# A change to a kernel

A Trainium2 kernel in raw Bass. Each change is traced through the code before it is run; then its result is given, and at the end why.

## The inputs

From the reference program:

~~~python
kernel_name = 'mk_conv_preact_d2_conv_nhwc384_e450c2'
_drawn_inputs = setup_inputs
def setup_inputs(seed: int = 0):
    np.random.seed(seed)
    _w = jnp.asarray
    def _rec_inputs():
        import jax
        import jax.numpy as jnp
        _gk = jax.random.key(seed)
        x = 0.0001064 + 1 * jax.random.normal(jax.random.fold_in(_gk, 1), (2, 256, 256, 384), jnp.float32)
        return x
    x = _rec_inputs()
    def _L0_conv_setup():
        import jax, jax.numpy as jnp
        import numpy as np
        WINDOW = (1, 5, 20)
        FILL = 1.0
        def box_sum(x, axis, w):
            if w == 1:
                return x
            lo = w // 2
            hi = w - lo - 1
            xm = jnp.moveaxis(x, axis, -1)
            shp = xm.shape
            xr = xm.reshape(-1, 1, shp[-1])
            k = jnp.ones((1, 1, w), x.dtype)
            y = jax.lax.conv_general_dilated(xr, k, window_strides=(1,), padding=[(lo, hi)])
            return jnp.moveaxis(y.reshape(shp), -1, axis)
        key = jax.random.key(seed)
        x = jax.random.normal(key, (2, 256, 256, 384), dtype=jnp.float32)
        return {'x': x}
    _L0_conv_all = _L0_conv_setup()
    _L0_conv_in = {k: v for k, v in _L0_conv_all.items() if k in ()}
    del _L0_conv_all
    def _L1_conv_setup():
        import jax, jax.numpy as jnp
        import numpy as np
        WINDOW = (1, 5, 20)
        FILL = 1.0
        def box_sum(x, axis, w):
            if w == 1:
                return x
            lo = w // 2
            hi = w - lo - 1
            xm = jnp.moveaxis(x, axis, -1)
            shp = xm.shape
            xr = xm.reshape(-1, 1, shp[-1])
            k = jnp.ones((1, 1, w), x.dtype)
            y = jax.lax.conv_general_dilated(xr, k, window_strides=(1,), padding=[(lo, hi)])
            return jnp.moveaxis(y.reshape(shp), -1, axis)
        key = jax.random.key(seed)
        x = jax.random.normal(key, (2, 256, 256, 384), dtype=jnp.float32)
        return {'x': x}
    _L1_conv_all = _L1_conv_setup()
    _L1_conv_in = {k: v for k, v in _L1_conv_all.items() if k in ()}
    del _L1_conv_all
    return {
        "x": x,
    }
def setup_inputs(seed=0):
    import zlib
    import numpy as np
    out = dict(_drawn_inputs(seed))
    spreads = {}
    factors = {}
    for name, (base, spread) in spreads.items():
        noise = np.random.default_rng([zlib.crc32(name.encode()), seed]).standard_normal(out[name].shape)
        drawn = base * np.exp(spread * noise) if base else spread * noise
        out[name] = jnp.asarray(drawn.astype(out[name].dtype))
    for name, factor in factors.items():
        out[name] = (out[name] * factor).astype(out[name].dtype)
    return out
~~~

## The kernel

This version passes the check below.

~~~python
from contextlib import ExitStack
import concourse.bass as bass
from concourse import mybir
from concourse.alu_op_type import AluOpType as ALU
F32 = mybir.dt.float32
ACT = mybir.ActivationFunctionType
P = 128
GROUPS = 32
EPS = 1e-5
W_BOX = 5
C_BOX = 20
C_LO = C_BOX // 2
C_HI = C_BOX - C_LO - 1
TILE_ROWS = 8
PAIRS = TILE_ROWS // 2
BODY = 2 * PAIRS
TINY = 2.0 ** -100
LN_SCALE = 2.0 ** 38
VAR_SCALE = 2.0 ** -40
LN2 = 0.6931471805599453
LN_TABLES = "natural_log_exp_and_others"
def similarity_layers_kernel(nc, x, out):
    B, H, W, C = x.shape
    HALVES = W // P
    KB = C // P
    CG = C // GROUPS
    SEGS = TILE_ROWS * HALVES
    PSEG = 2 * HALVES
    UNITS = 2 * KB
    TILES = H // TILE_ROWS
    NPAIR = H // 2
    LAYERS = 2
    PHASES = [(layer, b) for layer in range(LAYERS) for b in range(B)]
    NP_ = len(PHASES)
    assert W == 2 * P and C == 3 * P and TILES % 4 == 0 and B == 2 and TILES >= 8
    SPLIT = TILES // 2
    MID = SPLIT // 2
    UPFRONT = 2
    BESIDE = TILES - UPFRONT
    BESIDE_SPLIT = (SPLIT - UPFRONT) // 2
    BESIDE_END = BESIDE // 2
    REACH = W_BOX // 2
    WN = P + REACH
    HALF_COL = [0, P - REACH]
    c_span = [(max(0, P * k - C_HI), min(C, P * (k + 1) + C_LO)) for k in range(KB)]
    def tiles_of(t, b):
        return t[b].rearrange("h (j p) c -> p (h j) c", p=P)
    x1 = nc.dram_tensor("first_layer_out", x.shape, F32, kind="Internal").ap()
    source = [x, x1]
    target = [x1, out]
    with ExitStack() as ctx:
        def sb(name, shape, dt=F32):
            return ctx.enter_context(nc.sbuf_tensor(name, shape, dt))
        def sem(name):
            return ctx.enter_context(nc.semaphore(name))
        x_in = [sb(f"x_in{i}", [P, SEGS, C]) for i in range(2)]
        y_out = [sb(f"y_out{i}", [P, SEGS, C]) for i in range(2)]
        stat_tiles = [x_in[0], x_in[1], y_out[0], y_out[1]]
        centred = [sb(f"centred{i}", [P, PSEG, C]) for i in range(2)]
        square = [sb(f"square{i}", [P, PSEG, C]) for i in range(2)]
        sT = [sb(f"sT{i}", [P, KB, 2 * W]) for i in range(2)]
        tT = [sb(f"tT{i}", [P, KB, 2 * W]) for i in range(2)]
        recip = [sb(f"recip{i}", [P, PSEG, C]) for i in range(2)]
        newton = sb("newton", [P, PSEG, C])
        beside = sb("beside", [P, SEGS, C])
        out_stats = sb("out_stats", [P, GROUPS, SPLIT * 6])
        beside_stats = sb("beside_stats", [P, GROUPS, SPLIT * 6])
        lane_mv = [sb(f"lane_mv{b}", [P, 2, GROUPS, 2]) for b in range(B)]
        stat_tmp = sb("stat_tmp", [P, 5, GROUPS])
        stat_two = sb("stat_two", [P, 3, 2, GROUPS])
        rstd_row = sb("rstd_row", [P, C])
        mean_row = [sb(f"mean_row{i}", [P, C]) for i in range(2)]
        rstd_col = [sb(f"rstd_col{i}", [P, KB]) for i in range(NP_)]
        rvar_col = [sb(f"rvar_col{i}", [P, KB]) for i in range(NP_)]
        band_w = sb("band_w", [P, HALVES, WN])
        band_wc = sb("band_wc", [P, HALVES, WN])
        band_c = [sb(f"band_c{k}", [P, c_span[k][1] - c_span[k][0]]) for k in range(KB)]
        identity = sb("identity", [P, P])
        over_p = sb("over_p", [P, P])
        bias_ln = sb("bias_ln", [P, 1])
        bias_exp = sb("bias_exp", [P, 1])
        bias_var = sb("bias_var", [P, 1])
        bias_rstd = sb("bias_rstd", [P, 1])
        width_ps = [ctx.enter_context(nc.psum_tensor(f"width_ps{i}", [P, 2 * W], F32)) for i in range(3)]
        den_ps = [ctx.enter_context(nc.psum_tensor(f"den_ps{i}", [P, 512], F32)) for i in range(3)]
        num_ps = [ctx.enter_context(nc.psum_tensor(f"num_ps{i}", [P, 512], F32)) for i in range(2)]
        in_landed = [sem(f"in_landed{i}") for i in range(4)]
        out_landed = [sem(f"out_landed{i}") for i in range(2)]
        ones_set = sem("ones_set")
        bands_cut = sem("bands_cut")
        bands_ready = sem("bands_ready")
        constants_ready = sem("constants_ready")
        pool_chain = sem("pool_chain")
        beside_landed = sem("beside_landed")
        beside_done = sem("beside_done")
        tile_measured = sem("tile_measured")
        rows_centred = sem("rows_centred")
        rows_squared = sem("rows_squared")
        width_done = sem("width_done")
        width_taken = sem("width_taken")
        den_done = sem("den_done")
        num_done = sem("num_done")
        log_done = sem("log_done")
        recip_done = sem("recip_done")
        den_used = sem("den_used")
        num_used = sem("num_used")
        ratio_done = sem("ratio_done")
        rows_out = sem("rows_out")
        stats_done = sem("stats_done")
        dve_chain = sem("dve_chain")
        means_asked = sem("means_asked")
        means_given = sem("means_given")
        log_asked = sem("log_asked")
        log_given = sem("log_given")
        mean_ready = sem("mean_ready")
        params_ready = sem("params_ready")
        def pairs_before(ph):
            return ph * NPAIR
        def in_phase(ph, p):
            return (ph + 1, p - NPAIR) if isinstance(p, int) and p >= NPAIR else (ph, p)
        def is_opening(ph, p, n):
            return ph == 0 and isinstance(p, int) and p < n
        def looped(eng, n, body, peeled, cuts=()):
            calls = {at: call for at, call in cuts}
            starts = sorted({0, n} | set(calls) | {p for p in peeled} | {p + 1 for p in peeled if p + 1 < n})
            for lo, hi in zip(starts, starts[1:]):
                if calls.get(lo) is not None:
                    calls[lo]()
                if lo in peeled:
                    body(lo, lo)
                elif hi > lo:
                    with eng.Fori(lo, hi) as i:
                        body(i, lo)
        def finish_pair(ph):
            return BESIDE_END * BODY if ph == 0 else BODY
        chunk = GROUPS // PAIRS
        with nc.Block() as block:
            @block.sync
            def _(sp):
                view = tiles_of(x, 0)
                def measure_loads(i, lo):
                    for s in range(4):
                        if lo > 0:
                            sp.wait_ge(tile_measured, i * 4 + s - 3)
                        sp.dma_start(stat_tiles[s][:], view[:, bass.ds((i * 4 + s) * SEGS, SEGS), :]
                                     ).then_inc(in_landed[s], 16)
                looped(sp, TILES // 4, measure_loads, [0])
                for s in range(2):
                    sp.wait_ge(tile_measured, TILES - 3 + s)
                    sp.dma_start(x_in[s][:], tiles_of(x, 0)[:, s * SEGS:(s + 1) * SEGS, :]
                                 ).then_inc(in_landed[s], 16)
                def load_beside(n):
                    sp.dma_start(beside[:], tiles_of(x, 1)[:, bass.ds((UPFRONT + n) * SEGS, SEGS), :]
                                 ).then_inc(beside_landed, 16)
                for s in range(UPFRONT):
                    sp.wait_ge(tile_measured, TILES - 1 + s)
                    sp.dma_start(y_out[s][:], tiles_of(x, 1)[:, s * SEGS:(s + 1) * SEGS, :]
                                 ).then_inc(in_landed[2 + s], 16)
                    if s == 0:
                        load_beside(0)
                sp.wait_ge(beside_done, 3)
                load_beside(1)
                for ph, (layer, b) in enumerate(PHASES):
                    src = tiles_of(source[layer], b)
                    dst = tiles_of(target[layer], b)
                    bodies = TILES // 2
                    def move_tiles(i, lo):
                        last = lo == bodies - 1
                        for s in range(2):
                            m = i * 2 + s
                            if last and s == 1 and ph == NP_ - 1:
                                for g in range(PAIRS):
                                    sp.wait_ge(rows_out, pairs_before(ph) + m * PAIRS + g + 1)
                                    sp.dma_start(dst[:, m * SEGS + g * PSEG:m * SEGS + (g + 1) * PSEG, :],
                                                 y_out[1][:, g * PSEG:(g + 1) * PSEG, :]
                                                 ).then_inc(out_landed[1], 16)
                                continue
                            sp.wait_ge(rows_out, pairs_before(ph) + (m + 1) * PAIRS)
                            if not last:
                                sp.dma_start(x_in[s][:], src[:, bass.ds((m + 2) * SEGS, SEGS), :]
                                             ).then_inc(in_landed[s], 16)
                            elif ph + 1 < NP_:
                                nl, nb = PHASES[ph + 1]
                                if nl > 0:
                                    for o in range(2):
                                        sp.wait_ge(out_landed[o], 16 * (TILES // 2) * (nb + 1))
                                sp.dma_start(x_in[s][:], tiles_of(source[nl], nb)[:, s * SEGS:(s + 1) * SEGS, :]
                                             ).then_inc(in_landed[s], 16)
                            sp.dma_start(dst[:, bass.ds(m * SEGS, SEGS), :], y_out[s][:]
                                         ).then_inc(out_landed[s], 16)
                            if ph == 0 and lo < BESIDE_END - 1:
                                sp.wait_ge(beside_done, (m + 2) * 3)
                                load_beside(m + 2)
                    looped(sp, bodies, move_tiles, [bodies - 1], [(BESIDE_END - 1, None)] if ph == 0 else [])
                for s in range(2):
                    sp.wait_ge(out_landed[s], 16 * ((TILES // 2) * NP_ + s * (PAIRS - 1)))
            def loads_before(ph):
                return TILES // 4 + ph * (TILES // 2)
            @block.gpsimd
            def _(pool):
                pool.wait_ge(ones_set, 1)
                cuts = 0
                for j in range(HALVES):
                    for band in (band_w, band_wc):
                        off = HALF_COL[j] - P * j
                        nc.gpsimd.affine_select(out=band[:, j, :], in_=band[:, j, :], compare_op=ALU.is_ge, fill=0.0,
                                                base=off + REACH, pattern=[[1, WN]], channel_multiplier=-1
                                                ).then_inc(pool_chain, 1)
                        cuts += 1
                        pool.wait_ge(pool_chain, cuts)
                        nc.gpsimd.affine_select(out=band[:, j, :], in_=band[:, j, :], compare_op=ALU.is_ge, fill=0.0,
                                                base=REACH - off, pattern=[[-1, WN]], channel_multiplier=1
                                                ).then_inc(bands_cut, 1)
                for k in range(KB):
                    lo, hi = c_span[k]
                    n = hi - lo
                    nc.gpsimd.affine_select(out=band_c[k][:], in_=band_c[k][:], compare_op=ALU.is_ge, fill=0.0,
                                            base=lo - P * k + C_HI, pattern=[[1, n]], channel_multiplier=-1
                                            ).then_inc(pool_chain, 1)
                    cuts += 1
                    pool.wait_ge(pool_chain, cuts)
                    nc.gpsimd.affine_select(out=band_c[k][:], in_=band_c[k][:], compare_op=ALU.is_ge, fill=0.0,
                                            base=P * k + C_LO - lo, pattern=[[-1, n]], channel_multiplier=1
                                            ).then_inc(bands_cut, 1)
                nc.gpsimd.affine_select(out=identity[:], in_=identity[:], compare_op=ALU.is_equal, fill=0.0, base=0,
                                        pattern=[[1, P]], channel_multiplier=-1).then_inc(bands_cut, 1)
                def centre(ph, p, i, e):
                    slot, g = e // PAIRS, e % PAIRS
                    if isinstance(p, int) and p == 0:
                        pool.wait_ge(mean_ready, ph + 1)
                    if g == 0:
                        pool.wait_ge(in_landed[slot], (loads_before(ph) + i + 1) * 16)
                    if not (ph == 0 and isinstance(p, int) and p < 2):
                        pool.wait_ge(width_done, (ph * NPAIR + p - 1) * UNITS)
                    nc.gpsimd.tensor_tensor(centred[e % 2][:], x_in[slot][:, g * PSEG:(g + 1) * PSEG, :],
                                            mean_row[ph % 2][:].unsqueeze(1).to_broadcast([P, PSEG, C]),
                                            ALU.subtract).then_inc(rows_centred, 1)
                def add_ratio(ph, p, i, e):
                    slot, g = e // PAIRS, e % PAIRS
                    pool.wait_ge(ratio_done, ph * NPAIR + p + 1)
                    nc.gpsimd.tensor_tensor(y_out[slot][:, g * PSEG:(g + 1) * PSEG, :],
                                            x_in[slot][:, g * PSEG:(g + 1) * PSEG, :],
                                            y_out[slot][:, g * PSEG:(g + 1) * PSEG, :],
                                            ALU.subtract).then_inc(rows_out, 1)
                centre(0, 0, 0, 0)
                centre(0, 1, 0, 1)
                for ph in range(NP_):
                    def tiles(i, lo):
                        first, last = lo == 0, lo == NPAIR // BODY - 1
                        for e in range(BODY):
                            p = i * BODY + e
                            if last and e + 2 >= BODY:
                                if ph + 1 < NP_:
                                    centre(ph + 1, e + 2 - BODY, 0, e + 2 - BODY)
                            else:
                                centre(ph, p + 2, i + (e + 2) // BODY, (e + 2) % BODY)
                            if e > 0:
                                add_ratio(ph, p - 1, i, e - 1)
                            elif not first:
                                add_ratio(ph, p - 1, i - 1, BODY - 1)
                            elif ph > 0:
                                add_ratio(ph - 1, NPAIR - 1, TILES // 2 - 1, BODY - 1)
                    looped(pool, NPAIR // BODY, tiles, [0, NPAIR // BODY - 1])
                add_ratio(NP_ - 1, NPAIR - 1, TILES // 2 - 1, BODY - 1)
            @block.scalar
            def _(act):
                act.preload_act_table_set(LN_TABLES)
                act.wait_ge(constants_ready, 1)
                def finish_logs(ph):
                    n = ph + 1
                    act.wait_ge(log_asked, n)
                    nc.scalar.activation(stat_tmp[:, 3, :], stat_tmp[:, 2, :], ACT.Ln, bias=bias_var[:],
                                         scale=VAR_SCALE).then_inc(log_given, 1)
                    act.wait_ge(log_given, 2 * n - 1)
                    nc.scalar.activation(stat_tmp[:, 4, :], stat_tmp[:, 3, :], ACT.Exp, bias=bias_rstd[:],
                                         scale=-0.5).then_inc(log_given, 1)
                def squares(ph, p, par, half):
                    if half == 0:
                        act.wait_ge(rows_centred, ph * NPAIR + p + 1)
                        if not is_opening(ph, p, 2):
                            act.wait_ge(width_done, (ph * NPAIR + p - 1) * UNITS)
                    h = slice(half * 2, half * 2 + 2)
                    nc.scalar.activation(square[par][:, h, :], centred[par][:, h, :], ACT.Square
                                         ).then_inc(rows_squared, 1)
                def take(ph, p, par, k, is_t):
                    u = 2 * k + is_t
                    if u == 0:
                        if isinstance(p, int) and p == 0:
                            act.wait_ge(params_ready, ph + 1)
                        if not is_opening(ph, p, 2):
                            act.wait_ge(num_done, (ph * NPAIR + p - 1) * PSEG)
                    act.wait_ge(width_done, (ph * NPAIR + p) * UNITS + u + 1)
                    src = width_ps[u % 3][:]
                    if is_t:
                        nc.scalar.activation(tT[par][:, k, :], src, ACT.Copy, scale=rvar_col[ph][:, k:k + 1]
                                             ).then_inc(width_taken, 1)
                    else:
                        nc.scalar.activation(sT[par][:, k, :], src, ACT.Square, scale=rstd_col[ph][:, k:k + 1]
                                             ).then_inc(width_taken, 1)
                def invert(ph, p, par, i):
                    base = ph * NPAIR
                    if i == 0 and not is_opening(ph, p, 2):
                        act.wait_ge(ratio_done, base + p - 1)
                    act.wait_ge(den_done, (base + p) * PSEG + i + 1)
                    nc.scalar.activation(recip[par][:, i, :], den_ps[i % 3][:, 0:C], ACT.Ln, bias=bias_ln[:],
                                         scale=LN_SCALE).then_inc(log_done, 1)
                    act.wait_ge(log_done, (base + p) * PSEG + i + 1)
                    nc.scalar.activation(recip[par][:, i, :], recip[par][:, i, :], ACT.Exp, bias=bias_exp[:],
                                         scale=-1.0).then_inc(recip_done, 1)
                def step(ph, p, par):
                    (ph1, p1), (ph2, p2) = in_phase(ph, p + 1), in_phase(ph, p + 2)
                    for what in ("S0", "L0", "T0", "L1", "S1", "Q0", "T1", "L2", "Q1", "S2", "T2", "L3"):
                        n = int(what[1])
                        if what[0] == "L":
                            invert(ph, p, par, n)
                        elif what[0] == "Q":
                            if ph2 < NP_:
                                squares(ph2, p2, par, n)
                        elif ph1 < NP_:
                            take(ph1, p1, 1 - par, n, int(what[0] == "T"))
                finish_logs(0)
                for p in range(2):
                    for half in range(2):
                        squares(0, p, p, half)
                for k in range(KB):
                    take(0, 0, 0, k, 0)
                    take(0, 0, 0, k, 1)
                for ph in range(NP_):
                    def pairs(i, lo):
                        step(ph, i * 2, 0)
                        step(ph, i * 2 + 1, 1)
                    looped(act, NPAIR // 2, pairs, [0, NPAIR // 2 - 1],
                           [(finish_pair(ph) // 2, lambda: finish_logs(ph + 1))] if ph + 1 < NP_ else [])
            @block.tensor
            def _(pe):
                pe.wait_ge(bands_ready, 1)
                pe.wait_ge(constants_ready, 1)
                def finish_part(ph, part):
                    pe.wait_ge(means_asked, 3 * ph + part)
                    if part < 3:
                        for half in range(2):
                            last = nc.tensor.matmul(num_ps[part - 1][:, 0:GROUPS], over_p[:],
                                                    stat_two[:, 2 * (part - 1), half, :],
                                                    start=(half == 0), stop=(half == 1))
                    else:
                        for k in range(KB):
                            last = nc.tensor.transpose(den_ps[2][:, P * k:P * (k + 1)],
                                                       rstd_row[:, P * k:P * (k + 1)], identity[:])
                    last.then_inc(means_given, 1)
                def width_unit(ph, p, par, k, is_t):
                    u = 2 * k + is_t
                    if u == 0:
                        pe.wait_ge(rows_centred, ph * NPAIR + p + 1)
                    if u == 1:
                        pe.wait_ge(rows_squared, (ph * NPAIR + p + 1) * 2)
                    if not (is_opening(ph, p, 1) and u < 3):
                        pe.wait_ge(width_taken, (ph * NPAIR + p) * UNITS + u - 2)
                    data = square[par] if is_t else centred[par]
                    band = band_wc if is_t else band_w
                    bank = width_ps[u % 3]
                    for r in range(2):
                        for j in range(HALVES):
                            at = r * W + HALF_COL[j]
                            last = nc.tensor.matmul(bank[:, at:at + WN], data[:, r * 2 + j, P * k:P * (k + 1)],
                                                    band[:, j, :], start=(r == 0 and j == 0),
                                                    stop=(r == 1 and j == 1), skip_group_check=True)
                    last.then_inc(width_done, 1)
                def channel_unit(ph, p, par, i, is_num):
                    seg = (ph * NPAIR + p) * PSEG + i
                    if i == 0 and not is_num:
                        pe.wait_ge(width_taken, (ph * NPAIR + p + 1) * UNITS)
                    if is_num:
                        bank, data = num_ps[i % 2], sT[par]
                        if not (is_opening(ph, p, 1) and i < 2):
                            pe.wait_ge(num_used, seg - 1)
                    else:
                        bank, data = den_ps[i % 3], tT[par]
                        if not (is_opening(ph, p, 1) and i < 3):
                            pe.wait_ge(den_used, seg if i == 0 else seg - 2 if i == 3 else seg - 3)
                    at = (i // 2) * W + (i % 2) * P
                    for k in range(KB):
                        lo, hi = c_span[k]
                        last = nc.tensor.matmul(bank[:, lo:hi], data[:, k, at:at + P], band_c[k][:],
                                                start=(k == 0), stop=(k == KB - 1), skip_group_check=True)
                    last.then_inc(num_done if is_num else den_done, 1)
                def step(ph, p, par):
                    ph1, p1 = in_phase(ph, p + 1)
                    finishing = ph + 1 < NP_ and isinstance(p, int) and p == finish_pair(ph)
                    for what in ("S0", "F1", "D0", "F2", "T0", "D1", "S1", "F3", "N0", "T1", "D2", "S2", "N1", "T2",
                                 "D3", "N2", "N3"):
                        n = int(what[1])
                        if what[0] == "F":
                            if finishing:
                                finish_part(ph + 1, n)
                        elif what[0] in "DN":
                            if what == "D2" and finishing:
                                pe.wait_ge(params_ready, ph + 2)
                            channel_unit(ph, p, par, n, what[0] == "N")
                        elif ph1 < NP_:
                            width_unit(ph1, p1, 1 - par, n, int(what[0] == "T"))
                for part in (1, 2, 3):
                    finish_part(0, part)
                pe.wait_ge(params_ready, 1)
                for k in range(KB):
                    width_unit(0, 0, 0, k, 0)
                    width_unit(0, 0, 0, k, 1)
                for ph in range(NP_):
                    def pairs(i, lo):
                        step(ph, i * 2, 0)
                        step(ph, i * 2 + 1, 1)
                    looped(pe, NPAIR // 2, pairs,
                           [0, NPAIR // 2 - 1] + ([finish_pair(ph) // 2] if ph + 1 < NP_ else []))
            @block.vector
            def _(dve):
                links = [0]
                def link(instruction):
                    links[0] += 1
                    instruction.then_inc(dve_chain, 1)
                    dve.wait_ge(dve_chain, links[0])
                for j in range(HALVES):
                    nc.vector.memset(band_w[:, j, :], 1.0)
                    nc.vector.memset(band_wc[:, j, :], float(W_BOX))
                for k in range(KB):
                    nc.vector.memset(band_c[k][:], 1.0)
                nc.vector.memset(identity[:], 1.0).then_inc(ones_set, 1)
                nc.vector.memset(over_p[:], 0.5 / P)
                nc.vector.memset(bias_ln[:], TINY * LN_SCALE)
                nc.vector.memset(bias_exp[:], LN2 * 38)
                nc.vector.memset(bias_var[:], EPS * VAR_SCALE)
                nc.vector.memset(bias_rstd[:], -LN2 * 20).then_inc(constants_ready, 1)
                def measure(tile, groups, stats, column):
                    for g in groups:
                        last = nc.vector.bn_stats(stats[:, g, bass.ds(column * 6, 6)],
                                                  tile[:, :, CG * g:CG * (g + 1)])
                    return last
                def lane_totals(b, half, groups, stats):
                    for g in groups:
                        last = nc.vector.bn_aggr(lane_mv[b][:, half, g, :], stats[:, g, :])
                    link(last)
                for half in range(2):
                    with dve.Fori(0, SPLIT // 4) as i:
                        for s in range(4):
                            dve.wait_ge(in_landed[s], (half * (SPLIT // 4) + i + 1) * 16)
                            measure(stat_tiles[s], range(GROUPS), out_stats, i * 4 + s).then_inc(tile_measured, 1)
                    dve.wait_ge(tile_measured, (half + 1) * SPLIT)
                    lane_totals(0, half, range(GROUPS), out_stats)
                dve.wait_ge(bands_cut, 2 * HALVES + KB + 1)
                for d in range(REACH):
                    for j, col in ((0, d), (1, WN - 1 - d)):
                        last = nc.vector.tensor_scalar(band_wc[:, j, col:col + 1], band_w[:, j, col:col + 1],
                                                       float(REACH + 1 + d), None, ALU.mult)
                last.then_inc(bands_ready, 1)
                def ask_means(ph):
                    nc.vector.tensor_copy(stat_two[:, 0, :, :], lane_mv[PHASES[ph][1]][:, :, :, 0]
                                          ).then_inc(means_asked, 1)
                def finish(ph):
                    b = PHASES[ph][1]
                    asked, logs = 3 * ph, ph + 1
                    mean_l, var_l = lane_mv[b][:, :, :, 0], lane_mv[b][:, :, :, 1]
                    dve.wait_ge(means_given, asked + 1)
                    mean = num_ps[0][:, 0:GROUPS]
                    link(nc.vector.tensor_tensor(stat_two[:, 1, :, :], mean_l,
                                                 mean.unsqueeze(1).to_broadcast([P, 2, GROUPS]), ALU.subtract))
                    link(nc.vector.tensor_tensor(stat_two[:, 1, :, :], stat_two[:, 1, :, :], stat_two[:, 1, :, :],
                                                 ALU.mult))
                    nc.vector.tensor_tensor(stat_two[:, 2, :, :], stat_two[:, 1, :, :], var_l, ALU.add
                                            ).then_inc(means_asked, 1)
                    nc.vector.tensor_copy(mean_row[ph % 2][:].rearrange("p (g c) -> p g c", c=CG),
                                          mean.unsqueeze(2).to_broadcast([P, GROUPS, CG])
                                          ).then_inc(mean_ready, 1)
                    dve.wait_ge(means_given, asked + 2)
                    nc.vector.tensor_copy(stat_tmp[:, 2, :], num_ps[1][:, 0:GROUPS]).then_inc(log_asked, 1)
                    dve.wait_ge(log_asked, logs)
                    link(nc.vector.tensor_scalar(stat_tmp[:, 0, :], stat_tmp[:, 2, :], EPS, None, ALU.add))
                    dve.wait_ge(log_given, 2 * logs)
                    link(nc.vector.tensor_tensor(stat_tmp[:, 1, :], stat_tmp[:, 4, :], stat_tmp[:, 4, :], ALU.mult))
                    link(nc.vector.tensor_tensor(stat_tmp[:, 1, :], stat_tmp[:, 1, :], stat_tmp[:, 0, :], ALU.mult))
                    link(nc.vector.tensor_scalar(stat_tmp[:, 1, :], stat_tmp[:, 1, :], -0.5, 1.5, ALU.mult, ALU.add))
                    link(nc.vector.tensor_tensor(stat_tmp[:, 1, :], stat_tmp[:, 1, :], stat_tmp[:, 4, :], ALU.mult))
                    nc.vector.tensor_copy(rstd_row[:].rearrange("p (g c) -> p g c", c=CG),
                                          stat_tmp[:, 1, :].unsqueeze(2).to_broadcast([P, GROUPS, CG])
                                          ).then_inc(means_asked, 1)
                    dve.wait_ge(means_given, asked + 3)
                    link(nc.vector.tensor_copy(rstd_col[ph][:], den_ps[2][:, 0:C].rearrange(
                        "p (k n) -> p k n", n=P)[:, :, 0]))
                    nc.vector.tensor_tensor(rvar_col[ph][:], rstd_col[ph][:], rstd_col[ph][:], ALU.mult
                                            ).then_inc(params_ready, 1)
                    dve.wait_ge(params_ready, ph + 1)
                def approach(ph, p, par, i):
                    dve.wait_ge(recip_done, (ph * NPAIR + p) * PSEG + i + 1)
                    if i == 0 and not is_opening(ph, p, 1):
                        dve.wait_ge(ratio_done, ph * NPAIR + p)
                    nc.vector.scalar_tensor_tensor(newton[:, i, :], den_ps[i % 3][:, 0:C], TINY,
                                                   recip[par][:, i, :], ALU.add, ALU.mult).then_inc(den_used, 1)
                def weigh(ph, p, par, i):
                    dve.wait_ge(num_done, (ph * NPAIR + p) * PSEG + i + 1)
                    nc.vector.scalar_tensor_tensor(recip[par][:, i, :], num_ps[i % 2][:, 0:C], TINY,
                                                   recip[par][:, i, :], ALU.add, ALU.mult).then_inc(num_used, 1)
                def divide(ph, i, p, e):
                    slot, g = e // PAIRS, e % PAIRS
                    dve.wait_ge(num_used, (ph * NPAIR + p + 1) * PSEG)
                    dve.wait_ge(den_used, (ph * NPAIR + p + 1) * PSEG)
                    if g == 0 and not is_opening(ph, p, BODY):
                        dve.wait_ge(out_landed[slot], (ph * (TILES // 2) + i) * 16)
                    nc.vector.scalar_tensor_tensor(y_out[slot][:, g * PSEG:(g + 1) * PSEG, :], newton[:], 2.0,
                                                   recip[e % 2][:], ALU.subtract, ALU.mult).then_inc(ratio_done, 1)
                def measure_output(ph, i, lo, e):
                    q, early = e % PAIRS, e < PAIRS
                    quarter = range(q * chunk, (q + 1) * chunk)
                    layer, b = PHASES[ph]
                    if ph == 0 and lo == 0 and early:
                        if q == 0:
                            return
                        if q == 1:
                            dve.wait_ge(in_landed[3], (TILES // 4 + 1) * 16)
                        last = measure(y_out[1], range((q - 1) * chunk, GROUPS if q == 3 else q * chunk),
                                       beside_stats, 1)
                        if q == 3:
                            link(last)
                        return
                    if lo == 0 and early:
                        if ph > B:
                            return
                        tile, column, ends = ph * TILES - 1, TILES - SPLIT - 1, (PHASES[ph - 1][1], 1)
                    elif layer > 0:
                        return
                    else:
                        m = i * 2 + (-1 if early else 0)
                        tile = ph * TILES + m
                        column = m - SPLIT if lo > MID or (lo == MID and not early) else m
                        ends = (b, 0) if lo == MID and early else None
                    if q == 0:
                        dve.wait_ge(rows_out, (tile + 1) * PAIRS)
                    measure(y_out[1 if early else 0], quarter, out_stats, column).then_inc(stats_done, 1)
                    if ends:
                        dve.wait_ge(stats_done, tile * PAIRS + q + 1)
                        lane_totals(*ends, quarter, out_stats)
                def measure_beside(ph, i, lo, e, part):
                    q = e % PAIRS
                    if ph > 0 or lo >= BESIDE_END:
                        return
                    n = i * 2 + e // PAIRS
                    third = [range(GROUPS * t // 3, GROUPS * (t + 1) // 3) for t in range(3)]
                    if part == 0:
                        if lo == BESIDE_SPLIT and e < PAIRS and q < 3:
                            if q == 0:
                                dve.wait_ge(beside_done, n * 3)
                            lane_totals(1, 0, third[q], beside_stats)
                        if lo == BESIDE_END - 1 and e >= PAIRS and q > 0:
                            dve.wait_ge(beside_done, n * 3 + q)
                            lane_totals(1, 1, third[q - 1], beside_stats)
                    if q == 3:
                        return
                    if q == 0 and part == 0:
                        dve.wait_ge(beside_landed, (n + 1) * 16)
                    column = n + UPFRONT - (SPLIT if lo >= BESIDE_SPLIT else 0)
                    last = measure(beside, third[q][3 * part:3 * part + 3] if part < 2 else third[q][6:],
                                   beside_stats, column)
                    if part == 2:
                        last.then_inc(beside_done, 1)
                ask_means(0)
                finish(0)
                dve.wait_ge(in_landed[2], (TILES // 4 + 1) * 16)
                measure(y_out[0], range(GROUPS), beside_stats, 0).then_inc(tile_measured, 1)
                dve.wait_ge(tile_measured, TILES + 1)
                for ph in range(NP_):
                    def tiles(i, lo):
                        for e in range(BODY):
                            p, par = i * BODY + e, e % 2
                            approach(ph, p, par, 0)
                            approach(ph, p, par, 1)
                            weigh(ph, p, par, 0)
                            measure_beside(ph, i, lo, e, 0)
                            approach(ph, p, par, 2)
                            weigh(ph, p, par, 1)
                            measure_beside(ph, i, lo, e, 1)
                            approach(ph, p, par, 3)
                            weigh(ph, p, par, 2)
                            measure_beside(ph, i, lo, e, 2)
                            finishing = (ph + 1 < NP_ and e == BODY - 1 and lo == finish_pair(ph) // BODY - 1)
                            if finishing:
                                ask_means(ph + 1)
                            weigh(ph, p, par, 3)
                            if finishing:
                                finish(ph + 1)
                            divide(ph, i, p, e)
                            measure_output(ph, i, lo, e)
                    peeled = [0] + [MID] * (PHASES[ph][0] == 0) + [BESIDE_SPLIT, BESIDE_END - 1] * (ph == 0)
                    looped(dve, NPAIR // BODY, tiles, peeled)
def kernel(x):
    import numpy as np
    import concourse.bacc as bacc
    from concourse.bass_utils import run_bass_kernel_spmd
    nc = bacc.Bacc("TRN2", target_bir_lowering=False, num_devices=1, dynamic_dma_scratch_size=1024)
    a = np.ascontiguousarray(x)
    xin = nc.dram_tensor("in_x_dram", a.shape, mybir.dt.from_np(a.dtype), kind="ExternalInput").ap()
    out = nc.dram_tensor("out_0_dram", a.shape, mybir.dt.from_np(a.dtype), kind="ExternalOutput").ap()
    similarity_layers_kernel(nc, xin, out)
    r = run_bass_kernel_spmd(nc, [{"in_x_dram": a}], core_ids=[0])
    return r.results[0]["out_0_dram"]
~~~

## The check

Each version is built for the chip and then run in the instruction-level simulator with its race detector on. The run must end, and the outputs must be finite and agree with the reference within bounds. A version can fail by a data race, a semaphore race, a deadlock, NaN or inf, wrong values, a read of memory that it has not written, or a refusal by the build. The simulator fills memory that was never written with NaN and refuses most reads of bytes that still belong to an earlier tile.

## Change 1, to the kernel above

~~~diff
--- before.py
+++ after.py
@@ -3,6 +3,7 @@
 from concourse import mybir
 from concourse.alu_op_type import AluOpType as ALU
 F32 = mybir.dt.float32
+BF16 = mybir.dt.bfloat16
 ACT = mybir.ActivationFunctionType
 P = 128
 GROUPS = 32
@@ -19,6 +20,8 @@
 VAR_SCALE = 2.0 ** -40
 LN2 = 0.6931471805599453
 LN_TABLES = "natural_log_exp_and_others"
+def top_half(tile):
+    return tile[:].bitcast(BF16).rearrange("p k (n two) -> p k n two", two=2)[:, :, :, 1]
 def similarity_layers_kernel(nc, x, out):
     B, H, W, C = x.shape
     HALVES = W // P
@@ -43,6 +46,7 @@
     WN = P + REACH
     HALF_COL = [0, P - REACH]
     c_span = [(max(0, P * k - C_HI), min(C, P * (k + 1) + C_LO)) for k in range(KB)]
+    THIRDS_FROM = 2
     def tiles_of(t, b):
         return t[b].rearrange("h (j p) c -> p (h j) c", p=P)
     x1 = nc.dram_tensor("first_layer_out", x.shape, F32, kind="Internal").ap()
@@ -62,7 +66,11 @@
         tT = [sb(f"tT{i}", [P, KB, 2 * W]) for i in range(2)]
         recip = [sb(f"recip{i}", [P, PSEG, C]) for i in range(2)]
         newton = sb("newton", [P, PSEG, C])
-        beside = sb("beside", [P, SEGS, C])
+        with nc.sbuf_tensor("beside", [P, SEGS, C], F32) as beside:
+            pass
+        mid = [sb(f"mid{i}", [P, KB, 2 * W]) for i in range(2)]
+        low = [sb(f"low{i}", [P, KB, 2 * W], BF16) for i in range(2)]
+        spare = sb("spare", [P, KB, 2 * W])
         out_stats = sb("out_stats", [P, GROUPS, SPLIT * 6])
         beside_stats = sb("beside_stats", [P, GROUPS, SPLIT * 6])
         lane_mv = [sb(f"lane_mv{b}", [P, 2, GROUPS, 2]) for b in range(B)]
@@ -75,6 +83,7 @@
         band_w = sb("band_w", [P, HALVES, WN])
         band_wc = sb("band_wc", [P, HALVES, WN])
         band_c = [sb(f"band_c{k}", [P, c_span[k][1] - c_span[k][0]]) for k in range(KB)]
+        band_b = [sb(f"band_b{k}", [P, c_span[k][1] - c_span[k][0]], BF16) for k in range(KB)]
         identity = sb("identity", [P, P])
         over_p = sb("over_p", [P, P])
         bias_ln = sb("bias_ln", [P, 1])
@@ -98,6 +107,8 @@
         rows_squared = sem("rows_squared")
         width_done = sem("width_done")
         width_taken = sem("width_taken")
+        mid_cut = sem("mid_cut")
+        low_cut = sem("low_cut")
         den_done = sem("den_done")
         num_done = sem("num_done")
         log_done = sem("log_done")
@@ -369,6 +380,8 @@
                     seg = (ph * NPAIR + p) * PSEG + i
                     if i == 0 and not is_num:
                         pe.wait_ge(width_taken, (ph * NPAIR + p + 1) * UNITS)
+                        if ph >= THIRDS_FROM:
+                            pe.wait_ge(low_cut, ((ph - THIRDS_FROM) * NPAIR + p + 1) * KB)
                     if is_num:
                         bank, data = num_ps[i % 2], sT[par]
                         if not (is_opening(ph, p, 1) and i < 2):
@@ -380,8 +393,14 @@
                     at = (i // 2) * W + (i % 2) * P
                     for k in range(KB):
                         lo, hi = c_span[k]
-                        last = nc.tensor.matmul(bank[:, lo:hi], data[:, k, at:at + P], band_c[k][:],
-                                                start=(k == 0), stop=(k == KB - 1), skip_group_check=True)
+                        if is_num or ph < THIRDS_FROM:
+                            last = nc.tensor.matmul(bank[:, lo:hi], data[:, k, at:at + P], band_c[k][:],
+                                                    start=(k == 0), stop=(k == KB - 1), skip_group_check=True)
+                            continue
+                        for n, part in enumerate((top_half(data), top_half(mid[par]), low[par])):
+                            last = nc.tensor.matmul(bank[:, lo:hi], part[:, k, at:at + P], band_b[k][:],
+                                                    start=(k == 0 and n == 0), stop=(k == KB - 1 and n == 2),
+                                                    skip_group_check=True)
                     last.then_inc(num_done if is_num else den_done, 1)
                 def step(ph, p, par):
                     ph1, p1 = in_phase(ph, p + 1)
@@ -449,6 +468,8 @@
                     for j, col in ((0, d), (1, WN - 1 - d)):
                         last = nc.vector.tensor_scalar(band_wc[:, j, col:col + 1], band_w[:, j, col:col + 1],
                                                        float(REACH + 1 + d), None, ALU.mult)
+                for k in range(KB):
+                    last = nc.vector.tensor_copy(band_b[k][:], band_c[k][:])
                 last.then_inc(bands_ready, 1)
                 def ask_means(ph):
                     nc.vector.tensor_copy(stat_two[:, 0, :, :], lane_mv[PHASES[ph][1]][:, :, :, 0]
@@ -492,6 +513,14 @@
                         dve.wait_ge(ratio_done, ph * NPAIR + p)
                     nc.vector.scalar_tensor_tensor(newton[:, i, :], den_ps[i % 3][:, 0:C], TINY,
                                                    recip[par][:, i, :], ALU.add, ALU.mult).then_inc(den_used, 1)
+                def cut_mid(ph, p, par, k):
+                    dve.wait_ge(width_taken, (ph * NPAIR + p) * UNITS + 2 * k + 2)
+                    nc.vector.tensor_tensor(mid[par][:, k, :], tT[par][:, k, :], top_half(tT[par])[:, k, :],
+                                            ALU.subtract).then_inc(mid_cut, 1)
+                def cut_low(ph, p, par, k):
+                    dve.wait_ge(mid_cut, ((ph - THIRDS_FROM) * NPAIR + p) * KB + k + 1)
+                    nc.vector.tensor_tensor(low[par][:, k, :], mid[par][:, k, :], top_half(mid[par])[:, k, :],
+                                            ALU.subtract).then_inc(low_cut, 1)
                 def weigh(ph, p, par, i):
                     dve.wait_ge(num_done, (ph * NPAIR + p) * PSEG + i + 1)
                     nc.vector.scalar_tensor_tensor(recip[par][:, i, :], num_ps[i % 2][:, 0:C], TINY,
@@ -567,15 +596,29 @@
                     def tiles(i, lo):
                         for e in range(BODY):
                             p, par = i * BODY + e, e % 2
+                            ph1, p1 = in_phase(ph, p + 1)
+                            cuts = THIRDS_FROM <= ph1 < NP_
                             approach(ph, p, par, 0)
+                            if cuts:
+                                cut_mid(ph1, p1, 1 - par, 0)
                             approach(ph, p, par, 1)
+                            if cuts:
+                                cut_low(ph1, p1, 1 - par, 0)
                             weigh(ph, p, par, 0)
                             measure_beside(ph, i, lo, e, 0)
+                            if cuts:
+                                cut_mid(ph1, p1, 1 - par, 1)
                             approach(ph, p, par, 2)
+                            if cuts:
+                                cut_low(ph1, p1, 1 - par, 1)
                             weigh(ph, p, par, 1)
                             measure_beside(ph, i, lo, e, 1)
                             approach(ph, p, par, 3)
+                            if cuts:
+                                cut_mid(ph1, p1, 1 - par, 2)
                             weigh(ph, p, par, 2)
+                            if cuts:
+                                cut_low(ph1, p1, 1 - par, 2)
                             measure_beside(ph, i, lo, e, 2)
                             finishing = (ph + 1 < NP_ and e == BODY - 1 and lo == finish_pair(ph) // BODY - 1)
                             if finishing:
@@ -585,7 +628,7 @@
                                 finish(ph + 1)
                             divide(ph, i, p, e)
                             measure_output(ph, i, lo, e)
-                    peeled = [0] + [MID] * (PHASES[ph][0] == 0) + [BESIDE_SPLIT, BESIDE_END - 1] * (ph == 0)
+                    peeled = [0] + [MID] * (PHASES[ph][0] == 0) + [BESIDE_SPLIT, BESIDE_END - 1] * (ph == 0) + [NPAIR // BODY - 1]
                     looped(dve, NPAIR // BODY, tiles, peeled)
 def kernel(x):
     import numpy as np
~~~

### Trace

**1. Hunks in order.**
- `BF16`, `top_half`: a view of an fp32 tile as bf16 pairs, element 1 of each pair.
- `THIRDS_FROM = 2`: phases 2 and 3 take the new path.
- `beside` is allocated and released at once; `mid[2]`, `low[2]` (bf16) and `spare` follow.
- `band_b[3]`: bf16 copies of `band_c`.
- Semaphores `mid_cut`, `low_cut`.
- PE `channel_unit`: a wait on `low_cut`; the denominator becomes nine bf16 matmuls into `den_ps`.
- DVE: copies into `band_b`; `bands_ready` moves to the last copy.
- DVE: `cut_mid`, `cut_low`, placed between the approaches and weighs.
- DVE: body `NPAIR // BODY - 1` is peeled.

**2. Constants.** TILES=32, NPAIR=128, BODY=8 (16 bodies), SPLIT=16, MID=8, KB=3, UNITS=6, PSEG=4, BESIDE=30, BESIDE_SPLIT=7, BESIDE_END=15, NP_=4.

**3. Overlay.** `beside` is 16·384·4 = 24576 bytes per partition. `mid` is 2·3·512·4 = 12288, `low` is 2·3072 = 6144, `spare` is 6144: 24576 in all. If release returns the address, `out_stats` lands exactly after the old `beside`, so `spare` keeps the live statistics off its tail. The handle is still used after its scope; the printed lines show only an address being used, and no rule against it.

Does a late `beside` access meet a write of `mid`? Loads go up to `load_beside(m + 2)` with `lo < 14`, so i≤13, m≤27, n≤29. DVE waits `beside_landed` for 30·16 at n=29 in body 14 of phase 0, and its reads are followed by `beside_done` waits up to `n * 3 + q` = 29·3+3 = 90. The first `mid` write is on the same engine at the end of phase 1. Ordered; no other engine reads `beside`.

**4. Space.** Bytes per partition before: x_in and y_out 98304; centred, square, sT, tT, recip 5·12288 = 61440; newton 6144; beside 24576; two stats 24576; lane_mv 1024; stat_tmp 640; stat_two 768; rows 4608; columns 96; band_w and band_wc 2080; band_c (138+147+137)·4 = 1688; identity and over_p 1024; biases 16. Total 226984.

`band_b` adds 844, giving 227828. The Trainium skill's SBUF page gives 224 KiB active = 229376, less descriptor scratch, which this kernel sets to 1024: 228352. With rounding to 32 bytes, the old small tensors gain 160+72+112+32 = 376 and `band_b` costs 288+320+288 = 896, giving 228256. That leaves 96 bytes. It fits, narrowly; a coarser rounding such as 64 bytes would not, and the allocator's rounding is not printed.

**5. `band_b`.** `dve.wait_ge(bands_cut, 2 * HALVES + KB + 1)` is 8; Pool gives 4+3+1 = 8. So `band_c` is final when copied, and 0 and 1 are exact in bf16. The moved `bands_ready` sits on a later instruction of the same in-order VectorE queue; the three earlier `band_wc` writes were covered by a last-instruction increment already, and the Trainium skill states strict FIFO for that queue. PE waits for it before any matmul.

**6. Operand legality.** `top_half(tT[par])[:, k, :]` is [P, 512], step two elements, starting 2 bytes into a word: element-aligned for bf16. Both tensor_tensor inputs start at partition 0, so there is no quadrant split. Outputs are in SBUF, so the narrow PSUM write rule does not bear. Each bf16 matmul has a [128,128] stationary operand with step two and a bf16 moving operand no wider than 147, into fp32 PSUM in one bank: legal.

**7. Exactness.** Truncating fp32 keeps 8 significant bits; the remainder has at most 16, held exactly in `mid`. Its top half takes 8, and the remainder of at most 8 bits fits the bf16 `low`. Does the upper half sit at index 1? Words are little-endian, so yes. Three parts sum to tT exactly, apart from negligible underflow. Products with 0 or 1 are exact and accumulate in fp32.

**8. Accumulation flags.** Start only at k=0, n=0. Columns 0:138 are overwritten, then n=1,2 add. At k=1 (119:266), columns 119:138 add; 138:266 have clear bits and are overwritten by n=0, then added to. The same holds for 247:384. Numerator and denominator use different banks, so neither clears the other's bits.

**9. Peeling.** Phase 0 peels {0,7,8,14,15}, phase 1 {0,8,15}, phases 2 and 3 {0,15}. Is p an integer when the phase rolls over? In body 15, i=15, e=7, p=127 and `in_phase` gives (ph+1, 0). In symbolic loops p+1 never reaches 128. Does lo=15 alter `measure_output`? `lo > MID` still holds, as for lo=9, and m follows i. `measure_beside` returns at lo≥15. Unchanged.

**10. Semaphore counts.** First cut: phase 1, p=127, pair (2,0). `cut_mid` k=0 waits `width_taken` 256·6+2, the T0 take. `mid_cut` goes to 1; `cut_low` waits 1. Then 2,2 and 3,3. PE's D0 of (2,0) waits `low_cut` 3. Middle pair (2,60): low_cut 183. Last pair (3,127): 768; cuts for it occur at (3,126), and at (3,127) ph1=4 stops them. Each semaphore has one incrementing engine, in order.

**11. Deadlock?** ACT order in step p: S0 L0 T0 L1 S1 Q0 T1 L2 Q1 S2 T2 L3. DVE consumes L0, T0, L1, N0, T1, L2, N1, L3, T2, N2, N3. Every T it wants comes before the next L it wants, except T2, which precedes L3 already.

PE order, the `finish_part` steps aside: S0 D0 T0 D1 S1 N0 T1 D2 S2 N1 T2 D3 N2 N3. D3 waits for approach 0 (before any cut), N2 for weigh 0, N3 for weigh 1. Before weigh 0 DVE needs only T0 and L1; before weigh 1 only T1 and L2, all ahead on PE. `cut_mid` 2 needs T2, ahead of D3. The next D0 waits `low_cut`, met before `weigh(…, 3)` in the preceding DVE step, and that D0 lies behind the preceding N3 and S0. Q0 and Q1 need `centre(p + 2)`, which Pool does before `add_ratio(p - 1)`; its tile load at a boundary needs rows p-3 at the latest. No cycle.

At the phase-1 end, (2,0) needs `params_ready` 3, given by `finish(2)` in body 0 of phase 1. Closed.

**12. Reuse hazards.** Could DVE overwrite `mid[par]` or `low[par]` while PE reads pair q? Pair q+2 is cut in step q+1; `approach(q, 3)` had waited `recip_done`, which follows `act.wait_ge(den_done, …)` for all four segments. Closed. Could ACT overwrite tT under `cut_mid`? `take` for q+2 waits `num_done` through q; PE reached those after `low_cut` of q, hence after each `mid_cut` of q. Closed. `cut_low` reads `mid` behind its own `mid_cut` wait, so same-engine read-after-write is fenced. PE's `mid` reads follow `low_cut`, which follows `mid_cut`.

**13. First reads.** `mid` k is written across 512 columns before `top_half(mid)` is read; `low` likewise before PE; tT columns are fully written by the take with is_t=1 (`2 * k + 2`). Nothing unwritten is read.

**14. Weighing.** No fault was found. The riskiest access is the `mid`/`low` overlay with its reuse, closed by the `beside_landed` wait and by `dve.wait_ge(recip_done, …)`. The remaining doubt is the 96-byte space margin and use of a released handle. The forecast is a pass.

Verdict before the run: it passes the check (chance of passing: 85 in 100).

### Result

The version was refused by the build.

~~~text
AssertionError: ran out of SBUF while allocating tensor bias_var (dt.float32[128, 1]); need 4B, have 28B (base=229316, top=229344)
  line 641, in kernel: similarity_layers_kernel(nc, xin, out)
  line 91, in similarity_layers_kernel: bias_var = sb("bias_var", [P, 1])
  line 57, in sb: return ctx.enter_context(nc.sbuf_tensor(name, shape, dt))
~~~

## Trying a fix

Step 4 of the trace named this margin but missed its size. At `bias_var`, base=229316 and top=229344 leave have 28B for need 4B. A 32-byte rounding likely turns the 4 into 32, and `bias_rstd` follows. Packing the four one-column biases into one tile frees 96 bytes against the 64 lacking.

~~~diff
--- before.py
+++ after.py
@@ -87,8 +87,6 @@
         identity = sb("identity", [P, P])
         over_p = sb("over_p", [P, P])
-        bias_ln = sb("bias_ln", [P, 1])
-        bias_exp = sb("bias_exp", [P, 1])
-        bias_var = sb("bias_var", [P, 1])
-        bias_rstd = sb("bias_rstd", [P, 1])
+        biases = sb("biases", [P, 4])
+        bias_ln, bias_exp, bias_var, bias_rstd = [biases[:, n:n + 1] for n in range(4)]
         width_ps = [ctx.enter_context(nc.psum_tensor(f"width_ps{i}", [P, 2 * W], F32)) for i in range(3)]
         den_ps = [ctx.enter_context(nc.psum_tensor(f"den_ps{i}", [P, 512], F32)) for i in range(3)]
@@ -281,8 +279,8 @@
                     n = ph + 1
                     act.wait_ge(log_asked, n)
-                    nc.scalar.activation(stat_tmp[:, 3, :], stat_tmp[:, 2, :], ACT.Ln, bias=bias_var[:],
+                    nc.scalar.activation(stat_tmp[:, 3, :], stat_tmp[:, 2, :], ACT.Ln, bias=bias_var,
                                          scale=VAR_SCALE).then_inc(log_given, 1)
                     act.wait_ge(log_given, 2 * n - 1)
-                    nc.scalar.activation(stat_tmp[:, 4, :], stat_tmp[:, 3, :], ACT.Exp, bias=bias_rstd[:],
+                    nc.scalar.activation(stat_tmp[:, 4, :], stat_tmp[:, 3, :], ACT.Exp, bias=bias_rstd,
                                          scale=-0.5).then_inc(log_given, 1)
                 def squares(ph, p, par, half):
@@ -314,8 +312,8 @@
                         act.wait_ge(ratio_done, base + p - 1)
                     act.wait_ge(den_done, (base + p) * PSEG + i + 1)
-                    nc.scalar.activation(recip[par][:, i, :], den_ps[i % 3][:, 0:C], ACT.Ln, bias=bias_ln[:],
+                    nc.scalar.activation(recip[par][:, i, :], den_ps[i % 3][:, 0:C], ACT.Ln, bias=bias_ln,
                                          scale=LN_SCALE).then_inc(log_done, 1)
                     act.wait_ge(log_done, (base + p) * PSEG + i + 1)
-                    nc.scalar.activation(recip[par][:, i, :], recip[par][:, i, :], ACT.Exp, bias=bias_exp[:],
+                    nc.scalar.activation(recip[par][:, i, :], recip[par][:, i, :], ACT.Exp, bias=bias_exp,
                                          scale=-1.0).then_inc(recip_done, 1)
                 def step(ph, p, par):
@@ -444,8 +442,8 @@
                 nc.vector.memset(identity[:], 1.0).then_inc(ones_set, 1)
                 nc.vector.memset(over_p[:], 0.5 / P)
-                nc.vector.memset(bias_ln[:], TINY * LN_SCALE)
-                nc.vector.memset(bias_exp[:], LN2 * 38)
-                nc.vector.memset(bias_var[:], EPS * VAR_SCALE)
-                nc.vector.memset(bias_rstd[:], -LN2 * 20).then_inc(constants_ready, 1)
+                nc.vector.memset(bias_ln, TINY * LN_SCALE)
+                nc.vector.memset(bias_exp, LN2 * 38)
+                nc.vector.memset(bias_var, EPS * VAR_SCALE)
+                nc.vector.memset(bias_rstd, -LN2 * 20).then_inc(constants_ready, 1)
                 def measure(tile, groups, stats, column):
                     for g in groups:
~~~

If starts are rounded to 32 bytes, `bias_exp` began at 229312 and `bias_ln` at 229280. The packed tile of 16 bytes starts at 229280 and ends, padded, at 229312, leaving 32 bytes below top=229344. The four memsets touch separate columns and keep the `constants_ready` order. The refusal came before any instruction was built, so the released `beside` handle and the `bitcast` views are still untested. A pass is likelier than not. Chance of passing: 77 in 100.

The patched version passed the check.

The run confirms that packing the four biases makes the version fit; it does not tell rounded starts from rounded sizes, and the patched version was not run on a chip. It cures the fault for the check, adds no order, and gives up no overlap and no part of the change. The eight one-column-per-`KB` tensors `rstd_col` and `rvar_col` could have been packed in the same way.

## Why change 1 failed

Every tensor must fit, at its rounded size, between the builder's first address and its top. The build enforces this at each allocation. Recounted, 228192 bytes were available: the kernel before the change used 227360 and so had 832 to spare. `mid`, `low` and `spare` only refill the released `beside`, but `band_b` adds 896, which is 64 too many.

On a chip. The build refuses this version, so no program exists and nothing reaches a chip.

The trace in hindsight. Step 4 went wrong. Its tensor sum, 228256, recounts correctly, and the message agrees with its rounding to 32. Its limit does not hold: "229376, less descriptor scratch, which this kernel sets to 1024: 228352" assumed that the scratch was the only reservation. The message shows a top 32 bytes below 229376, and, with each start rounded up to 32 bytes, a first address that works out at 1152, 128 bytes above the scratch. Those 160 bytes turn "That leaves 96 bytes" into a shortage.

The printed code gave the tensor sizes and `dynamic_dma_scratch_size=1024`, but not the two smaller reservations; someone who knows the builder would have them. "It fits, narrowly" was therefore not established, and step 14 carried the margin only as a doubt.

Step 3 missed that the 6144-byte `spare` was idle room that could have held `band_b`, with its copies moved past the phase 0 uses of `beside`.

Step 6 is wrong on one operand: "Each bf16 matmul has a [128,128] stationary operand with step two" holds for the two `top_half` views, while `low[par]` is a bf16 tile read with step one; the operands are legal either way.

The recounted semaphore values and `beside` loads stand. The patched version keeps the overlay, the released handle and the cuts as they were, and its pass showed no second fault.

To carry over. When a change adds small tensors to a nearly full SBUF, round each tensor to 32 bytes and compare with the builder's real first and top addresses; a margin of about a hundred bytes below active size less scratch does not show that it fits.
